# A change to a kernel

A Trainium2 kernel in raw Bass. Each change is traced through the code before it is run; then its result is given, and at the end why.

## The kernel

This version passes the check below. Parts that the changes do not touch are left out, as marked.

~~~python
from contextlib import ExitStack
import concourse.bass as bass
from concourse import mybir
F32, BF16, FP16, I32 = mybir.dt.float32, mybir.dt.bfloat16, mybir.dt.float16, mybir.dt.int32
ALU, ACT, AX = mybir.AluOpType, mybir.ActivationFunctionType, mybir.AxisListType
P = 128
B, S, D = 2, 256, 512
TILES = B * S // P
TPB = S // P
DC = D // P
HEADS, KV, DH = 32, 8, 16
REP = HEADS // KV
QKC = (HEADS + KV) * DH // P
WQ, WK, WV = 0, HEADS * DH, (HEADS + KV) * DH
WALL = (HEADS + 2 * KV) * DH
SET = 8
SETS = HEADS // SET
PAIRS = SET // 2
KROWS = 4 * DH + 2
INTER = 1376
FC = -(-INTER // P)
GU, GD = D // P, INTER // P
MAGIC = 12582912.0
QB = 127.0
LN_EPS = 1e-5
ACT_MIN = 1e-5
PIECES = [(0, 512), (512, 512), (1024, INTER - 1024)]
def fwidth(j):
    return min(P, INTER - j * P)
def down_rows(j):
    if j < 8:
        return j, 8
    if j < 10:
        return 1024 + (j - 8), 2
    return 1280, 1
def gather_units():
    return [("gu", (m, c, p)) for p in range(len(PIECES)) for m in range(2) for c in range(DC)] + \
           [("down", j) for j in range(FC)]
def post_steps(b):
    return [(k, b) for k in ("attn_max", "attn_round", "attn_T", "attn_proj", "attn_ln", "ln_T", "ctx_mm", "ctx_ln", "x2_T")]
LEAD = 6
SLOTS = B * SETS * PAIRS
DOWN_EARLY = 5
DOWN_CUTS = [(0, 4), (4, 8), (8, FC)]
def spread(steps, first, last):
    return [(first + n * (last - first) // len(steps), step) for n, step in enumerate(steps)]
def make_plan():
    plan = [("const", 0), ("wsum", 0), ("ln1", 0), ("xqT", 0), ("xqT", 1), ("wscale", 0), ("ln1", 1), ("xqT", 2), ("xqT", 3),
            ("weights", 0), ("rowscale", 0), ("rowscale", 1), ("indices", 0)]
    plan += [("qk", (b, c)) for b in range(B) for c in (QKC - 1, *range(QKC - 1))] + [("qk_end", 0)]
    plan += [("v", t) for t in range(TILES)] + [("split", 0), ("ints", 0)]
    maxima = [("max", (s, q, pair)) for s in range(B * SETS) for q in range(TPB) for pair in range(PAIRS)]
    def max_steps(first, last):
        out = []
        for kind, (s, q, pair) in maxima[first:last]:
            out.append((kind, (s, q, pair)))
            if pair == PAIRS - 1:
                out.append(("max_end", (s, q)))
                if q == TPB - 1:
                    out.append(("maxT", s))
        return out
    extra = {z: [] for z in range(SLOTS + 1)}
    gather = gather_units()
    gu, down = gather[:6 * 4], gather[6 * 4:]
    half = SLOTS // B
    for z, step in spread(gu, 0, half) + spread(post_steps(0), half + 2, half + 9) + spread(down[:DOWN_EARLY], half, SLOTS):
        extra[z].append(step)
    ffn = [("ffn", (0, j)) for j in range(FC)]
    for z, step in spread(ffn[:6], half + 10, SLOTS):
        extra[z].append(step)
    ffn = ffn[6:]
    down = down[DOWN_EARLY:]
    lead = max_steps(0, 2 * LEAD)
    ctx = [("ctx_prep", (b, c)) for b in range(B) for c in range(2)]
    plan += lead[:4] + ctx[:1] + lead[4:8] + ctx[1:2] + lead[8:12] + [("onehots", 0)] + ctx[2:3] + lead[12:] + ctx[3:] + [("split_end", 0)]
    for z in range(SLOTS):
        ms = max_steps(2 * (z + LEAD), 2 * (z + LEAD) + 2)
        plan += ms[:1] + [("st", (z // 2, z % 2))] + ms[1:]
        e = list(extra[z])
        plan += e[:1]
        if z % 2 == 0 and z >= 2:
            plan += [("pv", z // 2 - 1)]
        if z % PAIRS == 1 and z > PAIRS:
            plan += [("norm", z // PAIRS - 1)]
        plan += e[1:]
        if z in (2, 3):
            plan += [("ctx_sum", z - 2)]
    plan += [("pv", SLOTS // 2 - 1), ("norm", B * SETS - 1)]
    post = post_steps(1)
    fill = ffn + down[:2] + [("down_mm", (0, 0, c)) for c in range(2)] + down[2:4] + [("down_mm", (0, 0, 2)), ("down_out", (0, 0))] + \
        [("down_mm", (0, 1, c)) for c in range(3)] + [("down_out", (0, 1))]
    fill = ffn[:] + [down[0], down[1], down[2], down[3], down[4], down[5]]
    for u in range(TPB):
        fill += [("down_mm", (0, u, c)) for c in range(3)] + [("down_out", (0, u))]
    for n, step in enumerate(post):
        k0, k1 = n * len(fill) // len(post), (n + 1) * len(fill) // len(post)
        plan += [step] + fill[k0:k1]
    plan += [("ffn", (1, j)) for j in range(FC)]
    for u in range(TPB):
        plan += [("down_mm", (1, u, c)) for c in range(3)]
    plan += [("down_out", (1, u)) for u in range(TPB)]
    return plan
def decoder_layer(nc, x, ctx, wT, woT, ln_w, ln_b, qscal, gidx, sc_all, zq_all, qg, qu, qd, cst, shifts, out):
    plan = make_plan()
    with ExitStack() as stack:
        def sb(name, shape, dt):
            return stack.enter_context(nc.sbuf_tensor(name, shape, dt))
        def sem(name):
            return stack.enter_context(nc.semaphore(name))
# ... lines 110 to 139 left out
        ctx_raw = w_gu[:, 0, 0:3, :].rearrange("p c n -> p (c n)")[:, 0:B * DC * D].rearrange(
            "p (b c n) -> p b c n", b=B, c=DC)
        qk_halves = w_up_flat[:, 0:(QKC + 1) * 2 * S // 2].bitcast(FP16).rearrange(
            "p (c a t) -> p c a t", a=2, c=QKC + 1)
        packed = [w_gu[:, m, DC - 1, :].bitcast(I32) for m in range(2)]
        packed_down = sb("packed_down", [P, 3, D], I32)
# ... lines 146 to 156 left out
        ones = sb("ones", [P, P], F32)
        ones16 = sb("ones16", [P, P], BF16)
        rowcode = sb("rowcode", [P, 3, P], F32)
        gix = sb("gix", [P, 19], I32)
# ... lines 161 to 171 left out
        recip = sb("recip", [P, 2, 2, PAIRS], F32)
        scal = sb("scal", [P, 4], F32)
        gate_act = trig
        diag = probs_flat[:, 0:TILES * P].rearrange("p (u t) -> p u t", u=TILES)
        w_abs = probs_flat[:, DC * D:2 * DC * D].rearrange("p (c n) -> p c n", c=DC)
        def tmp16(u):
            return tmp[:, u, 0, 0:D // 2].bitcast(BF16)
        magic = small[:, 0:1]
        half_neg = small[:, 1:2]
        top, mid = small[:, 2:3], small[:, 3:4]
        inv_n = small[:, 4:8]
        wsum = small[:, 8:12]
# ... lines 184 to 186 left out
        inv_s = small[:, 24:26]
# ... lines 188 to 190 left out
        st_bank = stack.enter_context(nc.psum_tensor("st_bank", [P, 4, 512], F32))
        dve_bank = [stack.enter_context(nc.psum_tensor(f"dve_bank{i}", [P, 512], F32)) for i in range(2)]
        pv_bank = stack.enter_context(nc.psum_tensor("pv_bank", [P, 512], F32))
        act_bank = stack.enter_context(nc.psum_tensor("act_bank", [P, 512], F32))
        in_x, in_w, in_wo, in_gb, in_cst, in_s = [sem(f"in_x{b}") for b in range(B)], sem("in_w"), sem("in_wo"), sem("in_gb"), sem("in_cst"), sem("in_s")
        in_ctx, in_q, in_sc, in_qd, in_trig = [sem(f"in_ctx{b}") for b in range(B)], sem("in_q"), sem("in_sc"), sem("in_qd"), sem("in_trig")
# ... lines 197 to 201 left out
        abank_full, abank_done = sem("abank_full"), sem("abank_done")
        wsum_ready, wscale_ready, w_scaled = sem("wsum_ready"), sem("wscale_ready"), sem("w_scaled")
        w_ready = sem("w_ready")
        const_ready = sem("const_ready")
# ... lines 206 to 212 left out
        ctx_step, ctx_ready = sem("ctx_step"), sem("ctx_ready")
# ... lines 214 to 228 left out
        scratch = nc.dram_tensor("qk_scratch", [B, QKC + 1, P, 2, S], FP16, kind="Internal").ap()
# ... lines 230 to 232 left out
        for kind, i in plan:
# ... lines 234 to 236 left out
        def wait_taken(eng, item):
            eng.wait_ge(pair_free[item % 2], item // 2 + 1)
        def wait_exp(eng, n, part):
            wait_taken(eng, st_items["st", (n, part)])
        block = stack.enter_context(nc.Block())
        taken = {}
        n = 0
        for kind, i in plan:
            for item in {"xqT": [i], "v": [i], "onehots": range(3), "maxT": [i], "attn_T": range(TPB),
                         "ln_T": range(TPB), "x2_T": range(TPB)}.get(kind, ()):
                n += 1
                taken[kind, i, item] = n
        def unit_size(unit):
            kind, i = unit
            return (P, PIECES[i[2]][1]) if kind == "gu" else (fwidth(i), D)
        class Ring:
            def __init__(self, slots):
                self.n, self.slots = 0, slots
            def fill(self, eng, free):
                if self.n >= self.slots:
                    eng.wait_ge(free, self.n - self.slots + 1)
                self.n += 1
                return (self.n - 1) % self.slots
            def take(self, eng, full):
                self.n += 1
                eng.wait_ge(full, self.n)
                return (self.n - 1) % self.slots
        class Pairs:
            def __init__(self):
                self.n = 0
            def fill(self, pe):
                if self.n >= 2:
                    pe.wait_ge(pair_free[self.n % 2], self.n // 2)
                self.n += 1
                return (self.n - 1) % 2
            def take(self, eng=None):
                self.n += 1
                if eng is not None:
                    eng.wait_ge(pair_full, self.n)
                return (self.n - 1) % 2
        @block.sync
        def _(sp):
            xt = x.rearrange("b (u p) d -> p (b u) d", p=P)
            sp.dma_start(state[:, 0:TPB, :], xt[:, 0:TPB, :]).then_inc(in_x[0], 16)
            sp.dma_start(gb[:, 0, :], ln_w.partition_broadcast(P)).then_inc(in_gb, 16)
            sp.dma_start(gb[:, 1, :], ln_b.partition_broadcast(P)).then_inc(in_gb, 16)
            sp.dma_start(ident[:, :], cst[:, 0:P]).then_inc(in_cst, 16)
            sp.dma_start(w_raw, wT).then_inc(in_w, 16)
            sp.dma_start(state[:, TPB:, :], xt[:, TPB:, :]).then_inc(in_x[1], 16)
            sp.dma_start(wo_raw, woT).then_inc(in_wo, 16)
            sp.dma_start(trig[:, :, :], cst[:, P:P + 2 * S]).then_inc(in_trig, 16)
            sp.dma_start(scal[:, :], qscal).then_inc(in_s, 16)
            sp.dma_start(shift[:, :], shifts).then_inc(in_s, 16)
            sp.dma_start(gix[:, :], gidx).then_inc(in_s, 16)
            sp.dma_start(zq[96:P, :], zq_all).then_inc(in_sc, 16)
            sp.dma_start(rowcode[:, :, :], cst[:, P + 2 * S:4 * P + 2 * S]).then_inc(in_s, 16)
            halves = 0
            for kind, i in plan:
                if kind == "qk":
                    b, c = i
                    halves += 1
                    sp.wait_ge(halves_ready, halves)
                    n = 2 if c == QKC - 1 else 1
                    sp.dma_start(scratch[b, c:c + n].rearrange("c p a t -> p c (a t)"),
                                 qk_halves[:, c:c + n, :, :].rearrange("p c a t -> p c (a t)")).then_inc(scratch_ready, 16)
                    if halves % QKC == 0:
                        sp.wait_ge(scratch_ready, 16 * halves)
                        for r, a, kc in ((0, 0, QKC - 1), (1, 0, QKC), (2, 1, QKC), (3, 1, QKC - 1)):
                            dst = qk_stack[DH * r:DH * (r + 1), b, :, :]
                            src = scratch[b, :, :, a, :].rearrange("c (j d) t -> d (c j) t", d=DH)
                            sp.dma_start(dst[:, 0:HEADS, :], src[:, 0:HEADS, :]).then_inc(stack_ready[b], 16)
                            sp.dma_start(dst[:, HEADS:, :], src[:, kc * KV:(kc + 1) * KV, :]).then_inc(stack_ready[b], 16)
                if kind == "weights":
                    for b in range(B):
                        sp.dma_start(ctx_raw[:, b, :, :], ctx[:, b, :, :]).then_inc(in_ctx[b], 16)
                if kind == "rowscale" and i == B - 1:
                    sp.wait_ge(w_ready, 2)
                    sp.dma_start(s_f32[0:96, :], sc_all).then_inc(in_sc, 16)
                    sp.dma_start(packed[0], qg).then_inc(in_q, 16)
                    sp.dma_start(packed[1], qu).then_inc(in_q, 16)
                    sp.dma_start(packed_down[:, :, :], qd).then_inc(in_qd, 16)
                if kind == "maxT":
                    s = i
                    sp.wait_ge(abank_done, taken["maxT", s, s])
                    b, h0 = s // SETS, SET * (s % SETS)
                    for a in range(2):
                        sp.dma_start(qk_stack[4 * DH + a:4 * DH + a + 1, b, h0:h0 + SET, :],
                                     maxT[SET * a:SET * (a + 1), s % 2, :]).then_inc(m_stacked[s % 2], 16)
                if kind == "down_out":
                    b, u = i
                    t = TPB * b + u
                    sp.wait_ge(out_ready, t + 1)
                    sp.dma_start(out.rearrange("b (u p) d -> p (b u) d", p=P)[:, t, :],
                                 state[:, t, :]).then_inc(stored, 16)
            sp.wait_ge(stored, 16 * TILES)
        @block.tensor
        def _(pe):
            ring, aring, pairs = Ring(2), Ring(1), Pairs()
            rows = [0]
            def transpose_rows(k):
                rows[0] += 1
                pe.wait_ge(rowq_ready, rows[0])
                aring.fill(pe, abank_done)
                dst = act_bank[:, 0:D // 2].bitcast(BF16)
                src = tmp16(k)
                for c in range(DC):
                    last = pe.transpose(dst[:, c * P:(c + 1) * P], src[:, c * P:(c + 1) * P], ident16[:, :])
                last.then_inc(abank_full, 1)
            for kind, i in plan:
                if kind == "wscale":
                    pe.wait_ge(wsum_ready, 4)
                    k = ring.fill(pe, bank_free)
                    pe.matmul(dve_bank[k][:, 0:4], ones[:, :], wsum, start=True, stop=True).then_inc(bank_full, 1)
                if kind == "xqT":
                    if i == 0:
                        pe.wait_ge(const_ready, 1)
                    transpose_rows(i % TPB)
                if kind == "rowscale":
                    b = i
                    pe.wait_ge(diag_ready, b + 1)
                    k = ring.fill(pe, bank_free)
                    for u in range(TPB):
                        last = pe.matmul(dve_bank[k][:, u * P:(u + 1) * P], ones[:, :], diag[:, TPB * b + u, :], start=True, stop=True)
                    last.then_inc(bank_full, 1)
                if kind == "qk":
                    b, c = i
                    pe.wait_ge(w_ready, 1)
                    pe.wait_ge(abank_done, taken["xqT", TPB * b + TPB - 1, TPB * b + TPB - 1])
                    k = ring.fill(pe, bank_free)
                    for a, w in enumerate((w_q, w_swap)):
                        for kc in range(DC):
# ... lines 368 to 370 left out
                if kind == "v":
                    aring.fill(pe, abank_done)
                    for kc in range(DC):
                        last = pe.matmul(act_bank[:, 0:P], rowT[:, kc, i * P:(i + 1) * P], w_q[:, kc, WV:WALL],
                                         start=(kc == 0), stop=(kc == DC - 1))
                    last.then_inc(abank_full, 1)
                if kind == "ctx_sum":
                    pe.wait_ge(ctx_ready, 2 * (i + 1))
                    k = ring.fill(pe, bank_free)
                    for kc in range(DC):
                        last = pe.matmul(dve_bank[k][:, :], ones16[:, :], ctx_q[:, i, kc, :],
                                         start=(kc == 0), stop=(kc == DC - 1))
                    last.then_inc(bank_full, 1)
                if kind == "onehots":
                    pe.wait_ge(onehotT_ready, 1)
                    for n0 in range(0, 19, 8):
                        aring.fill(pe, abank_done)
                        n1 = min(19, n0 + 8)
                        dst = act_bank[:, :].bitcast(BF16)
                        for n in range(n0, n1):
                            last = pe.transpose(dst[:, (n - n0) * P:(n - n0 + 1) * P], onehotT[:, n, :], ident16[:, :])
                        last.then_inc(abank_full, 1)
                if kind == "max":
                    s, q, pair = i
                    b, h0 = s // SETS, SET * (s % SETS)
                    if i == (SETS * b, 0, 0):
                        pe.wait_ge(stack_ready[b], 16 * 8)
                    k = ring.fill(pe, bank_free)
                    for e in range(2):
                        h = h0 + 2 * pair + e
                        last = pe.matmul(dve_bank[k][:, e * S:(e + 1) * S], qk_stack[0:4 * DH, b, h, q * P:(q + 1) * P],
                                         qk_stack[0:4 * DH, b, HEADS + h // REP, :], start=True, stop=True)
                    last.then_inc(bank_full, 1)
                if kind == "maxT":
                    pe.wait_ge(m_ready, TPB * (i + 1))
                    aring.fill(pe, abank_done)
                    dst = act_bank[:, :].bitcast(FP16)
                    for q in range(TPB):
                        last = pe.transpose(dst[0:2 * SET, q * P:(q + 1) * P],
                                            mhalf[:, q, :, :].rearrange("p a h -> p (a h)"), identh[:, :])
                    last.then_inc(abank_full, 1)
                if kind in ("gu", "down"):
                    if kind == "gu":
                        m, c, piece = i
                        n0, nn = PIECES[piece]
                        col, kk = DC * m + c, P
                        if i == (0, 0, 0):
                            pe.wait_ge(abank_done, taken["onehots", 0, 2])
                            pe.wait_ge(srows_ready, 1)
                            pe.wait_ge(z_ready, 1)
                    else:
                        n0, nn, col, kk = 0, D, 2 * DC + i, fwidth(i)
                    zeros, scales = s_rows[96:P, n0:n0 + nn], s_rows[0:96, n0:n0 + nn]
                    if kind == "down":
                        zeros, scales = (s_rows[rows_, 0:8 * P].rearrange("p (v i) -> p v i", i=P)[:, :, 0:D // 8]
                                         for rows_ in (slice(96, P), slice(0, 96)))
                    n = units.index((kind, i))
                    a = pairs.fill(pe)
                    pe.matmul(st_bank[0:kk, 2 * a, 0:nn], onehot[96:P, col, 0:kk], zeros,
                              start=True, stop=False, tile_position=(96, 0))
                    pe.matmul(st_bank[0:kk, 2 * a + 1, 0:nn], onehot[0:96, col, 0:kk], scales, start=True, stop=True)
                    pe.wait_ge(nib_ready, n + 1)
                    pe.matmul(st_bank[0:kk, 2 * a, 0:nn], ident16[0:kk, 0:kk], nib16[0:kk, n % 2, 0:nn],
                              start=False, stop=True).then_inc(pair_full, 1)
                if kind == "st":
                    n, part = i
                    s, kc = n // TPB, n % TPB
                    b, h0 = s // SETS, SET * (s % SETS)
                    if kc == 0 and part == 0:
                        pe.wait_ge(m_stacked[s % 2], 32 * (s // 2 + 1))
                    a = pairs.fill(pe)
                    for e in range(2):
                        h = h0 + 2 * (2 * part + e)
                        last = pe.matmul(st_bank[:, 2 * a + e, :], qk_stack[0:KROWS, b, HEADS + h // REP, kc * P:(kc + 1) * P],
                                         qk_stack[0:KROWS, b, h:h + 2, :], start=True, stop=True)
                    last.then_inc(pair_full, 1)
                if kind == "pv":
# ... lines 448 to 450 left out
                    if n == 0:
                        pe.wait_ge(abank_done, taken["v", TILES - 1, TILES - 1])
                    if kc == 0 and s >= 1:
                        pe.wait_ge(oT_ready, s)
# ... lines 455 to 474 left out
                if kind == "attn_proj":
                    for u in range(TPB):
                        t = TPB * i + u
                        pe.wait_ge(w_ready, 2)
                        pe.wait_ge(abank_done, taken["attn_T", i, u])
                        k = ring.fill(pe, bank_free)
                        for kc in range(DC):
# ... lines 482 to 487 left out
                if kind == "ctx_mm":
                    for u in range(TPB):
                        t = TPB * i + u
                        pe.wait_ge(abank_done, taken["ln_T", i, u])
                        k = ring.fill(pe, bank_free)
                        for kc in range(DC):
                            last = pe.matmul(dve_bank[k][:, 0:1], rowT[:, kc, t * P:(t + 1) * P], ones16[:, 0:1],
                                             start=(kc == 0), stop=(kc == DC - 1))
                        last.then_inc(bank_full, 1)
# ... lines 497 to 500 left out
                        last.then_inc(bank_full, 1)
                if kind == "x2_T":
                    for u in range(TPB):
                        t = TPB * i + u
                        pe.wait_ge(x2_ready, t + 1)
                        aring.fill(pe, abank_done)
                        for c in range(DC):
                            last = pe.transpose(act_bank[:, c * P:(c + 1) * P], state[:, t, c::DC], ident[:, :])
                        last.then_inc(abank_full, 1)
                if kind == "ffn":
                    b, j = i
                    if j == 0:
                        pe.wait_ge(abank_done, taken["x2_T", b, TPB - 1])
                    if j % 4 == 0:
                        pe.wait_ge(wgu_ready, 2 * DC * (j // 4 + 1))
# ... lines 516 to 522 left out
                if kind == "down_mm":
# ... lines 524 to 529 left out
                    if cut == 0 and b == 0:
                        if u == 0:
                            pe.wait_ge(oT_ready, B * SETS)
                        else:
                            pe.wait_ge(down_free, u)
                    if cut == 0 and b > 0:
                        down_k = ring.fill(pe, bank_free)
                    bank = dve_bank[down_k] if b > 0 else pv_bank
                    for j in range(j0, j1):
                        w = fwidth(j)
                        last = pe.matmul(bank[:, :], hT[0:w, j, u * P:(u + 1) * P], w_down[j][0:w, :],
                                         start=(j == 0), stop=(j == FC - 1))
                    if j1 == FC:
                        last.then_inc(bank_full if b > 0 else down_full, 1)
        @block.scalar
        def _(act):
            aring, pairs = Ring(1), Pairs()
            counts = {"norm": 0}
            def scale_rows(src):
                for u in range(TPB):
                    counts["norm"] += 1
                    act.wait_ge(norm_ready, counts["norm"])
                    act.activation(tmp[:, u, 1, :], src(u), ACT.Copy, scale=amax[:, u, 2:3]).then_inc(scaled_ready, 1)
            def evacuate_rows(t):
                aring.take(act, abank_full)
                act.activation(rowT[:, :, t * P:(t + 1) * P],
                               act_bank[:, 0:D // 2].bitcast(BF16).rearrange("p (c t) -> p c t", c=DC),
                               ACT.Copy).then_inc(abank_done, 1)
            def cast(n):
                kk, nn = unit_size(units[n])
                act.wait_ge(unpacked, n + 1)
                if n >= 2:
                    wait_taken(act, st_items[units[n - 2]])
                act.activation(nib16[0:kk, n % 2, 0:nn], nibbles[0:kk, n % 2, 0:nn], ACT.Copy).then_inc(nib_ready, 1)
            for kind, i in plan:
# ... lines 565 to 572 left out
                if kind == "wscale":
                    act.wait_ge(wscale_ready, 1)
                    for n, (a, e) in enumerate(((WQ, WK), (WK, WV), (WV, WALL))):
                        last = act.activation(w_raw[:, :, a:e], w_raw[:, :, a:e], ACT.Copy, scale=wscale[:, n:n + 1])
                    last.then_inc(w_scaled, 1)
                    act.activation(wo_raw, wo_raw, ACT.Copy, scale=wscale[:, 3:4]).then_inc(w_scaled, 1)
                if kind == "ln1":
                    scale_rows(lambda u: tmp[:, u, 0, :])
                if kind == "xqT":
                    evacuate_rows(i)
                if kind == "qk":
                    b, c = i
                    n = qk_steps.index(i)
                    act.wait_ge(turned_ready, n + 1)
                    if b >= 1:
                        act.wait_ge(scratch_ready, 16 * QKC * b)
                    if c == QKC - 1:
                        act.activation(qk_halves[:, c + 1, 1, :], tmp[:, n % 2, 1, 0:S], ACT.Copy)
                    act.activation(qk_halves[:, c, 0, :], tmp[:, n % 2, 1, 0:S], ACT.Copy).then_inc(high_ready, 1)
                if kind == "v":
                    aring.take(act, abank_full)
                    act.wait_ge(vscale_ready, i // TPB + 1)
                    act.wait_ge(v_cleared, 1)
                    act.activation(v_rows[:, i, :, 0:DH], act_bank[:, 0:P].rearrange("p (g d) -> p g d", g=KV),
                                   ACT.Copy, scale=row_s[:, i, 1:2]).then_inc(abank_done, 1)
                if kind == "ctx_prep":
                    b, part = i
                    raw, quantised = (m[:, b, 2 * part:2 * part + 2, :] for m in (ctx_raw, ctx_q))
                    act.wait_ge(in_ctx[b], 16)
                    n = 3 * (2 * b + part)
                    act.wait_ge(const_ready, 2)
                    act.activation(raw, raw, ACT.Relu, scale=inv_s[:, 1:2], bias=scal[:, 3:4]).then_inc(ctx_step, 1)
                    act.wait_ge(ctx_step, n + 1)
                    act.activation(raw, raw, ACT.Identity, bias=magic).then_inc(ctx_step, 1)
                    act.wait_ge(ctx_step, n + 2)
                    act.activation(raw, raw, ACT.Relu, scale=-1.0, bias=top).then_inc(ctx_step, 1)
                    act.wait_ge(ctx_step, n + 3)
                    act.activation(quantised, raw, ACT.Identity, scale=-1.0, bias=mid).then_inc(ctx_ready, 1)
                if kind == "onehots":
                    for n0 in range(0, 19, 8):
                        aring.take(act, abank_full)
                        n1 = min(19, n0 + 8)
                        act.activation(onehot[:, n0:n1, :],
                                       act_bank[:, :].bitcast(BF16).rearrange("p (k r) -> p k r", r=P)[:, 0:n1 - n0, :],
                                       ACT.Copy).then_inc(abank_done, 1)
                if kind == "split":
                    act.wait_ge(in_sc, 32)
                    act.activation(s_rows[0:32, :], s_f32[0:32, :], ACT.Copy).then_inc(s_split, 1)
                    act.activation(s_part[0:96, :], s_f32[0:96, :], ACT.Copy).then_inc(s_split, 1)
                if kind == "split_end":
                    act.wait_ge(s_rest_ready, 1)
                    act.activation(s_rows[32:64, :], s_rest[32:64, :], ACT.Copy).then_inc(s_split, 1)
                    act.activation(s_part[64:96, :], s_rest[64:96, :], ACT.Copy).then_inc(s_split, 1)
                    cast(0)
                if kind in ("gu", "down"):
                    n = units.index((kind, i))
                    kk, nn = unit_size(units[n])
                    a = pairs.take(act)
                    act.activation(nib16[0:kk, n % 2, 0:nn], st_bank[0:kk, 2 * a, 0:nn], ACT.Copy).then_inc(centred_ready, 1)
                    if n + 1 < len(units):
                        cast(n + 1)
                if kind == "maxT":
                    s = i
                    aring.take(act, abank_full)
                    if s >= 2:
                        act.wait_ge(m_stacked[s % 2], 32 * (s // 2))
                    act.activation(maxT[:, s % 2, :], act_bank[0:2 * SET, 0:S // 2].bitcast(FP16), ACT.Copy).then_inc(abank_done, 1)
                if kind == "st":
                    n, part = i
                    if n >= 2 and part == 0:
                        act.wait_ge(probs_used, n - 1)
                    a = pairs.take(act)
                    act.activation(probs[:, n % 2, part * 4 * S:(part + 1) * 4 * S],
                                   st_bank[:, 2 * a:2 * a + 2, :].rearrange("p a n -> p (a n)"),
                                   ACT.Exp).then_inc(pair_free[a], 1)
# ... lines 648 to 655 left out
                if kind in ("attn_T", "ln_T"):
                    for u in range(TPB):
                        evacuate_rows(TPB * i + u)
                if kind == "x2_T":
                    for u in range(TPB):
                        t = TPB * i + u
                        aring.take(act, abank_full)
                        act.activation(x2T[:, :, t * P:(t + 1) * P],
                                       act_bank[:, :].rearrange("p (c t) -> p c t", c=DC), ACT.Copy).then_inc(abank_done, 1)
                if kind == "ffn":
                    b, j = i
# ... lines 667 to 671 left out
                    act.activation(gate_act[0:w, n % 2, :], st_bank[0:w, 2 * a, 0:S], ACT.Tanh,
                                   scale=0.5).then_inc(tanh_ready, 1)
        @block.gpsimd
        def _(pool):
            n = 0
            steps = [0]
            def done(ins):
                steps[0] += 1
                ins.then_inc(pool_step, 1)
                pool.wait_ge(pool_step, steps[0])
            done(pool.memset(v_rows[:, :, :, :], 0.0))
            done(pool.memset(qk_stack[4 * DH:KROWS, :, HEADS:, :], -1.0))
            pool.memset(v_rows[:, :, :, DH:DH + 1], 1.0).then_inc(v_cleared, 1)
            pool.wait_ge(v_cleared, 1)
            pool.wait_ge(const_ready, 1)
            for kind, i in plan:
                if kind in ("ln1", "attn_proj", "ctx_mm") or (kind == "down_out"):
                    for u in range(1 if kind == "down_out" else TPB):
                        u = i[1] if kind == "down_out" else u
                        n += 1
                        pool.wait_ge(var_ready, n)
                        pool.tensor_tensor(rstd[:, u:u + 1], mv[:, u, 2:3], half_neg, ALU.pow).then_inc(rstd_ready, 1)
                        pool.wait_ge(rstd_ready, n)
                if kind == "indices":
                    pool.wait_ge(in_s, 64)
                    f = gixf
                    done(pool.tensor_copy(f[:, 0, :], gix[:, :]))
                    gu_cols, d_cols = slice(0, 2 * DC), slice(2 * DC, 19)
                    for cols, g in ((gu_cols, GU), (d_cols, GD)):
                        done(pool.tensor_scalar(f[:, 1, cols], f[:, 0, cols], 0.0, float(g), ALU.is_lt, ALU.mult))
                    done(pool.tensor_tensor(f[:, 2, :], f[:, 0, :], f[:, 1, :], ALU.add))
                    for cols, g in ((gu_cols, GU), (d_cols, GD)):
                        done(pool.tensor_scalar(f[:, 0, cols], f[:, 2, cols], 0.0, float(g - 1), ALU.max, ALU.min))
                    for k in range(19):
                        done(pool.tensor_scalar(onehotT[:, k, :], rowcode[:, 0 if k < DC else 1 if k < 2 * DC else 2, :],
                                                f[:, 0, k:k + 1], None, ALU.is_equal))
                    pool.sem_inc(onehotT_ready, 1)
                if kind == "split":
                    pool.wait_ge(s_split, 2)
                    pool.tensor_tensor(s_rest[0:96, :], s_f32[0:96, :], s_part[0:96, :], ALU.subtract).then_inc(s_rest_ready, 1)
                    pool.wait_ge(s_rest_ready, 1)
                if kind == "ints":
                    pool.wait_ge(z_ints_ready, 1)
                    z = z_int[96:P, :, :]
                    for dst, src in ((s_rows[96:P, 0:1024].rearrange("p (v i) -> p v i", v=8), z[:, :, 0:128]),
                                     (s_rows[96:P, 1024:1280].rearrange("p (c i r) -> p r c i", c=2, r=4),
                                      z[:, :, 128:160].rearrange("p (r c) i -> p r c i", c=2)),
                                     (s_rows[96:P, 1280:INTER].rearrange("p (i v) -> p v i", v=8), z[:, :, 160:172])):
                        done(pool.tensor_scalar(dst, src, -1.0, -1.0, ALU.mult, ALU.add))
                    pool.sem_inc(z_ready, 1)
                if kind == "split_end":
                    pool.wait_ge(s_split, 4)
                    pool.tensor_tensor(s_rows[64:96, :], s_rest[64:96, :], s_part[64:96, :], ALU.subtract).then_inc(srows_ready, 1)
                    pool.wait_ge(srows_ready, 1)
        @block.vector
        def _(dve):
            ring = Ring(2)
            steps, lns, scaled = [0], [0], [0]
            def link(*instructions):
                for ins in instructions:
                    steps[0] += 1
                    ins.then_inc(dve_step, 1)
                dve.wait_ge(dve_step, steps[0])
            def statistics(tiles):
                link(*[dve.bn_stats(stats[:, t % TPB, 0:6], state[:, t, :]) for t in tiles])
                link(*[dve.bn_aggr(mv[:, t % TPB, 0:2], stats[:, t % TPB, 0:6]) for t in tiles])
                for t in tiles:
                    dve.tensor_scalar(mv[:, t % TPB, 2:3], mv[:, t % TPB, 1:2], LN_EPS, None, ALU.add).then_inc(var_ready, 1)
                lns[0] += len(tiles)
            def normalise(tiles):
                dve.wait_ge(rstd_ready, lns[0])
                link(*[dve.tensor_scalar(state[:, t, :], state[:, t, :], mv[:, t % TPB, 0:1], rstd[:, t % TPB:t % TPB + 1],
                                         ALU.subtract, ALU.mult) for t in tiles])
            def unpack(n):
                kind, i = units[n]
                kk, nn = unit_size(units[n])
                if kind == "gu":
                    m, c, piece = i
                    n0 = PIECES[piece][0]
                    src, amount = packed[m][:, n0:n0 + nn], 4 * c
                else:
                    part = 0 if i < 8 else 1 if i < 10 else 2
                    src, amount = packed_down[0:kk, part, :], 4 * (i - (0, 8, 10)[part])
                dve.tensor_scalar(nibbles[0:kk, n % 2, 0:nn], src, amount, 15, ALU.logical_shift_right,
                                  ALU.bitwise_and).then_inc(unpacked, 1)
            def quantise_rows(tiles, src):
                link(*[dve.tensor_reduce(amax[:, u, 0:1], src(u), AX.X, ALU.max, apply_absolute_value=True) for u in range(TPB)])
                link(*[dve.tensor_scalar(row_s[:, t, 0:1], amax[:, u, 0:1], ACT_MIN, 1.0 / QB, ALU.max, ALU.mult)
                       for u, t in enumerate(tiles)])
            for kind, i in plan:
# ... lines 762 to 769 left out
                if kind == "wscale":
# ... lines 771 to 782 left out
                    dve.scalar_tensor_tensor(out=ss_off12, in0=ss_off1, scalar=float(D), in1=off2,
                                             op0=ALU.mult, op1=ALU.mult).then_inc(const_ready, 1)
                if kind == "weights":
                    for b in range(B):
# ... lines 787 to 799 left out
                if kind == "ln1":
# ... lines 801 to 805 left out
                    if b >= 1:
                        dve.wait_ge(abank_done, taken["xqT", TPB * b - 1, TPB * b - 1])
                    link(*[dve.scalar_tensor_tensor(out=tmp[:, u, 1, :], in0=state[:, t, :], scalar=mv[:, u, 0:1],
                                                    in1=gb[:, 0, :], op0=ALU.subtract, op1=ALU.mult)
# ... lines 810 to 823 left out
                if kind == "rowscale":
# ... lines 825 to 829 left out
                    dve.sem_inc(bank_free, 1)
                if kind in ("qk", "qk_end"):
                    n = qk_steps.index(i) if kind == "qk" else len(qk_steps)
                    if kind == "qk":
                        b, c = i
                        k = ring.take(dve, bank_full)
                        fold = k_fold if c == QKC - 1 else wmean[:, 0:1]
                        rot = tmp[:, n % 2, 0, :]
                        dve.scalar_tensor_tensor(out=rot, in0=dve_bank[k][:, :], scalar=fold,
                                                 in1=trig_s[:, b, :, :].rearrange("p a t -> p (a t)"),
                                                 op0=ALU.mult, op1=ALU.mult).then_inc(bank_free, 1)
                    if n >= 1:
                        _, c = qk_steps[n - 1]
                        dve.wait_ge(high_ready, n)
                        low = [dve.tensor_tensor(qk_halves[:, c, 1, :], tmp[:, (n - 1) % 2, 1, 0:S], qk_halves[:, c, 0, :],
                                                 ALU.subtract)]
                        if c == QKC - 1:
                            low.append(dve.tensor_tensor(qk_halves[:, c + 1, 0, :], tmp[:, (n - 1) % 2, 1, 0:S],
                                                         qk_halves[:, c, 0, :], ALU.subtract))
                        for ins in low[:-1]:
                            link(ins)
                        low[-1].then_inc(halves_ready, 1)
                    if kind == "qk":
                        dve.wait_ge(bank_free, ring.n)
                        if n >= 2:
                            dve.wait_ge(halves_ready, n - 1)
                        dve.tensor_tensor(tmp[:, n % 2, 1, 0:S], rot[:, 0:S], rot[:, S:2 * S], ALU.add).then_inc(turned_ready, 1)
                if kind == "ctx_sum":
                    b = i
                    if b == 0:
                        dve.wait_ge(halves_ready, len(qk_steps))
                    k = ring.take(dve, bank_full)
                    dve.tensor_scalar(corr[:, b, :], dve_bank[k][:, :], ss_off1, ss_off12, ALU.mult, ALU.add).then_inc(bank_free, 1)
                if kind == "ints":
                    dve.wait_ge(in_sc, 32)
                    link(*[dve.tensor_scalar(z_int[96:P, j, :], zq[96:P, :], 4 * j, 15, ALU.logical_shift_right,
                                             ALU.bitwise_and) for j in range(8)])
                    dve.sem_inc(z_ints_ready, 1)
                    dve.wait_ge(in_q, 32)
                    dve.wait_ge(in_qd, 16)
                    link(*[dve.tensor_scalar(packed[m], packed[m], shift[:, 0:1], None, ALU.logical_shift_right) for m in range(2)],
                         dve.tensor_scalar(packed_down[:, 1, :], packed_down[:, 1, :], shift[:, 1:2], None, ALU.logical_shift_right),
                         dve.tensor_scalar(packed_down[:, 2, :], packed_down[:, 2, :], shift[:, 2:3], None, ALU.logical_shift_right))
                if kind == "split_end":
                    unpack(0)
                    unpack(1)
                    dve.wait_ge(scratch_ready, 16 * QKC * B)
                    dve.wait_ge(ctx_ready, 2 * B)
                    dve.wait_ge(abank_done, taken["onehots", 0, 2])
                if kind == "max":
                    s, q, pair = i
                    k = ring.take(dve, bank_full)
                    dve.tensor_reduce(mrow[:, q, 0, 2 * pair:2 * pair + 2],
                                      dve_bank[k][:, :].rearrange("p (e k) -> p e k", e=2), AX.X, ALU.max).then_inc(bank_free, 1)
                if kind == "max_end":
                    s, q = i
                    dve.wait_ge(bank_free, ring.n)
                    if s >= 1:
                        dve.wait_ge(abank_done, taken["maxT", s - 1, s - 1])
                    link(dve.tensor_copy(mhalf[:, q, 0, :], mrow[:, q, 0, :]))
                    dve.tensor_tensor(mhalf[:, q, 1, :], mrow[:, q, 0, :], mhalf[:, q, 0, :], ALU.subtract).then_inc(m_ready, 1)
                    dve.wait_ge(m_ready, TPB * s + q + 1)
                if kind in ("gu", "down"):
                    n = units.index((kind, i))
                    kk, nn = unit_size(units[n])
                    if kind == "gu":
                        m, c, piece = i
                        dst = w_gu[:, m, c, PIECES[piece][0]:PIECES[piece][0] + nn]
                    else:
                        dst = w_down[i][0:kk, :]
                    if kind == "down" and i == DOWN_EARLY:
                        wait_exp(dve, SLOTS // 2 - 1, 0)
                        wait_exp(dve, SLOTS // 2 - 1, 1)
                    item = st_items[kind, i]
                    a = item % 2
                    dve.wait_ge(centred_ready, n + 1)
                    link(dve.tensor_tensor(dst, nib16[0:kk, n % 2, 0:nn], st_bank[0:kk, 2 * a + 1, 0:nn], ALU.mult))
                    dve.sem_inc(pair_free[a], 1)
                    dve.sem_inc(wgu_ready if kind == "gu" else wd_ready, 1)
                    if n + 2 < len(units):
                        unpack(n + 2)
                if kind == "norm":
                    s = i
                    b, h0 = s // SETS, SET * (s % SETS)
                    k = ring.take(dve, bank_full)
                    o = dve_bank[k][:, :].rearrange("p (q e r d) -> p q e r d", q=TPB, e=2, r=PAIRS)
                    link(*[dve.reciprocal(recip[:, q, :, :], o[:, q, :, :, DH]) for q in range(TPB)])
                    pieces = []
                    for q in range(TPB):
# ... lines 919 to 944 left out
                if kind == "attn_ln":
                    tiles = range(TPB * b, TPB * b + TPB)
                    normalise(tiles)
                    link(*[dve.tensor_scalar(tmp[:, u, 1, :], state[:, t, :], inv_s[:, 0:1], scal[:, 1:2], ALU.mult, ALU.add)
                           for u, t in enumerate(tiles)])
                    link(*[dve.tensor_scalar(tmp[:, u, 1, :], tmp[:, u, 1, :], 0.0, 255.0, ALU.max, ALU.min) for u in range(TPB)])
# ... lines 951 to 983 left out
                if kind == "down_out":
                    b, u = i
                    t = TPB * b + u
                    if b == 0:
                        dve.wait_ge(down_full, u + 1)
                        src, freed = pv_bank, down_free
                    else:
                        src, freed = dve_bank[ring.take(dve, bank_full)], bank_free
                    row = state[:, t, :].rearrange("p (i v) -> p v i", v=8)
                    dve.tensor_tensor(row, row, src[:, :].rearrange("p (v i) -> p v i", v=8), ALU.add).then_inc(freed, 1)
                    dve.wait_ge(freed, u + 1 if b == 0 else ring.n)
                    statistics([t])
                    normalise([t])
                    dve.sem_inc(out_ready, 1)
def kernel(**inputs):
# ... lines 999 to 1002 left out
    def pack(m):
        return np.ascontiguousarray(m.reshape(-1, P, m.shape[1]).transpose(1, 0, 2))
    part = np.arange(P)
# ... lines 1006 to 1057 left out
    args = [nc.dram_tensor(n, v.shape, mybir.dt.from_np(v.dtype), kind="ExternalInput").ap() for n, v in arrays.items()]
    out = nc.dram_tensor("out", (B, S, D), F32, kind="ExternalOutput").ap()
# ... lines 1060 to 1063 left out
~~~

## The check

Each version is built for the chip and then run in the instruction-level simulator with its race detector on. The run must end, and the outputs must be finite and agree with the reference within bounds. A version can fail by a data race, a semaphore race, a deadlock, NaN or inf, wrong values, a read of memory that it has not written, or a refusal by the build. The simulator fills memory that was never written with NaN and refuses most reads of bytes that still belong to an earlier tile. The race detector takes semaphore waits and drains, with what follows from them, as order. Queue order serves between TensorE's matmuls and transposes, except in the row-tile case below; on another engine it does not order a compute instruction's write after an earlier compute instruction's read, whatever the distance. It also counts as data races, when nothing orders them, two engines on one PSUM bank and 32-partition quadrant, reads included; two matmuls from different row tiles of one tiling mode into one bank and quadrant; and two Pool instructions in which different Q7 cores both read or both write the same 16 partitions, the cores being counted from each operand's start partition. A wait on an engine's compute instruction covers its earlier compute instructions. Most reads of SBUF or PSUM bytes last written under another tensor's name are refused, padding included.

## Change 1, to the kernel above

~~~diff
--- before.py
+++ after.py
@@ -44,10 +44,19 @@
 DOWN_CUTS = [(0, 4), (4, 8), (8, FC)]
 def spread(steps, first, last):
     return [(first + n * (last - first) // len(steps), step) for n, step in enumerate(steps)]
+def W(n):
+    return [("warm", n)] if n else []
 def make_plan():
     plan = [("const", 0), ("wsum", 0), ("ln1", 0), ("xqT", 0), ("xqT", 1), ("wscale", 0), ("ln1", 1), ("xqT", 2), ("xqT", 3),
             ("weights", 0), ("rowscale", 0), ("rowscale", 1), ("indices", 0)]
-    plan += [("qk", (b, c)) for b in range(B) for c in (QKC - 1, *range(QKC - 1))] + [("qk_end", 0)]
+    ctx = [("ctx_op", (b, part, k)) for b in range(B) for part in range(2) for k in range(4)]
+    for b in range(B):
+        for c in (QKC - 1, *range(QKC - 1)):
+            plan += [("qk", (b, c))]
+            if (b, c) != (0, QKC - 1):
+                plan += ctx[:1]
+                ctx = ctx[1:]
+    plan += [("qk_end", 0)]
     plan += [("v", t) for t in range(TILES)] + [("split", 0), ("ints", 0)]
     maxima = [("max", (s, q, pair)) for s in range(B * SETS) for q in range(TPB) for pair in range(PAIRS)]
     def max_steps(first, last):
@@ -71,20 +80,22 @@
     ffn = ffn[6:]
     down = down[DOWN_EARLY:]
     lead = max_steps(0, 2 * LEAD)
-    ctx = [("ctx_prep", (b, c)) for b in range(B) for c in range(2)]
-    plan += lead[:4] + ctx[:1] + lead[4:8] + ctx[1:2] + lead[8:12] + [("onehots", 0)] + ctx[2:3] + lead[12:] + ctx[3:] + [("split_end", 0)]
+    plan += lead[:3] + [("onehots", 0)] + lead[3:6] + [("split_end", 0)] + lead[6:]
     for z in range(SLOTS):
         ms = max_steps(2 * (z + LEAD), 2 * (z + LEAD) + 2)
-        plan += ms[:1] + [("st", (z // 2, z % 2))] + ms[1:]
+        plan += ms[:1] + [("st", (z // 2, z % 2))] + W(3) + ms[1:] + W(2)
         e = list(extra[z])
-        plan += e[:1]
+        plan += e[:1] + W(2)
         if z % 2 == 0 and z >= 2:
             plan += [("pv", z // 2 - 1)]
         if z % PAIRS == 1 and z > PAIRS:
             plan += [("norm", z // PAIRS - 1)]
-        plan += e[1:]
-        if z in (2, 3):
-            plan += [("ctx_sum", z - 2)]
+        plan += e[1:] + W(2)
+        if z < 7:
+            plan += ctx[:1]
+            ctx = ctx[1:]
+        if z in (8, 9):
+            plan += [("ctx_sum", z - 8)]
     plan += [("pv", SLOTS // 2 - 1), ("norm", B * SETS - 1)]
     post = post_steps(1)
     fill = ffn + down[:2] + [("down_mm", (0, 0, c)) for c in range(2)] + down[2:4] + [("down_mm", (0, 0, 2)), ("down_out", (0, 0))] + \
@@ -332,7 +343,7 @@
         @block.tensor
         def _(pe):
             ring, aring, pairs = Ring(2), Ring(1), Pairs()
-            rows = [0]
+            rows, wide = [0], [False]
             def transpose_rows(k):
                 rows[0] += 1
                 pe.wait_ge(rowq_ready, rows[0])
@@ -343,6 +354,14 @@
                     last = pe.transpose(dst[:, c * P:(c + 1) * P], src[:, c * P:(c + 1) * P], ident16[:, :])
                 last.then_inc(abank_full, 1)
             for kind, i in plan:
+                if kind == "warm":
+                    if wide[0]:
+                        pe.wait_ge(abank_done, aring.n)
+                        wide[0] = False
+                    for _ in range(i):
+                        pe.matmul(act_bank[:, 384:512], ones16[:, :], ones16[:, :], start=True, stop=True)
+                if kind in ("onehots", "x2_T"):
+                    wide[0] = True
                 if kind == "wscale":
                     pe.wait_ge(wsum_ready, 4)
                     k = ring.fill(pe, bank_free)
@@ -595,19 +614,22 @@
                     act.wait_ge(v_cleared, 1)
                     act.activation(v_rows[:, i, :, 0:DH], act_bank[:, 0:P].rearrange("p (g d) -> p g d", g=KV),
                                    ACT.Copy, scale=row_s[:, i, 1:2]).then_inc(abank_done, 1)
-                if kind == "ctx_prep":
-                    b, part = i
+                if kind == "ctx_op":
+                    b, part, k = i
                     raw, quantised = (m[:, b, 2 * part:2 * part + 2, :] for m in (ctx_raw, ctx_q))
-                    act.wait_ge(in_ctx[b], 16)
-                    n = 3 * (2 * b + part)
-                    act.wait_ge(const_ready, 2)
-                    act.activation(raw, raw, ACT.Relu, scale=inv_s[:, 1:2], bias=scal[:, 3:4]).then_inc(ctx_step, 1)
-                    act.wait_ge(ctx_step, n + 1)
-                    act.activation(raw, raw, ACT.Identity, bias=magic).then_inc(ctx_step, 1)
-                    act.wait_ge(ctx_step, n + 2)
-                    act.activation(raw, raw, ACT.Relu, scale=-1.0, bias=top).then_inc(ctx_step, 1)
-                    act.wait_ge(ctx_step, n + 3)
-                    act.activation(quantised, raw, ACT.Identity, scale=-1.0, bias=mid).then_inc(ctx_ready, 1)
+                    if k == 0:
+                        act.wait_ge(in_ctx[b], 16)
+                        act.wait_ge(const_ready, 2)
+                    else:
+                        act.wait_ge(ctx_step, 3 * (2 * b + part) + k)
+                    if k == 0:
+                        act.activation(raw, raw, ACT.Relu, scale=inv_s[:, 1:2], bias=scal[:, 3:4]).then_inc(ctx_step, 1)
+                    if k == 1:
+                        act.activation(raw, raw, ACT.Identity, bias=magic).then_inc(ctx_step, 1)
+                    if k == 2:
+                        act.activation(raw, raw, ACT.Relu, scale=-1.0, bias=top).then_inc(ctx_step, 1)
+                    if k == 3:
+                        act.activation(quantised, raw, ACT.Identity, scale=-1.0, bias=mid).then_inc(ctx_ready, 1)
                 if kind == "onehots":
                     for n0 in range(0, 19, 8):
                         aring.take(act, abank_full)
@@ -874,7 +896,6 @@
                     unpack(0)
                     unpack(1)
                     dve.wait_ge(scratch_ready, 16 * QKC * B)
-                    dve.wait_ge(ctx_ready, 2 * B)
                     dve.wait_ge(abank_done, taken["onehots", 0, 2])
                 if kind == "max":
                     s, q, pair = i
~~~

### Trace

Step 1. The hunks, in order.
- `W(n)` is new and yields `("warm", n)` plan entries.
- The qk part of the plan: `ctx_prep` is split into sixteen `ctx_op` steps, one after each qk step but the first. These touch `ctx_raw` (a view of `w_gu`), `ctx_q`, `ctx_step` and `ctx_ready`.
- The lead part: `onehots` and `split_end` move earlier among the max steps.
- The slot loop: warm steps are added, the remaining `ctx_op` steps sit at z < 7, and `ctx_sum` moves from z = 2, 3 to z = 8, 9.
- PE: the flag `wide` and the warm matmuls into `act_bank[:, 384:512]`.
- ACT: `ctx_prep` becomes `ctx_op`, with the same four activations.
- DVE: `dve.wait_ge(ctx_ready, 2 * B)` leaves `split_end`.

Step 2. How many ctx steps land where? QKC = 40*16/128 = 5, so there are 10 qk steps and 9 of them carry a `ctx_op`. The list runs b, part, k. Entries 0 to 7 are all of b = 0, and entry 8 is (1,0,0). Entries 9 to 15 are (1,0,1), (1,0,2), (1,0,3), (1,1,0) to (1,1,3), placed at z = 0 to 6. All 16 are used; the counts agree.

Step 3. Do the `ctx_op` waits keep their values? For k > 0 the wait is `3 * (2 * b + part) + k`. For (0,0,1) that is 1, for (0,0,3) it is 3, for (1,0,1) it is 7, for (1,1,3) it is 12. Three increments of `ctx_step` come per group, and the old waits were n+1, n+2, n+3 with the same n. The values match. `const_ready` at 2 is raised by DVE, the printed raise being in `wscale`, before qk in the plan. The `in_ctx` loads are issued by the sync queue in `weights`, ahead of its qk waits. No cycle shows here.

Step 4. Does `ctx_sum` at z = 8, 9 still find its data? PE waits `ctx_ready, 2 * (i + 1)`: 2 for b = 0, 4 for b = 1. The fourth increment comes from (1,1,3) at z = 6 on ACT, before z = 9. `corr` is consumed in the context-LN part, whose DVE lines are left out; `post_steps(0)` begins at z = 18, after z = 9. The order is kept on the DVE queue as far as printed, and nothing blocks.

Step 5. What did the removed `dve.wait_ge(ctx_ready, 2 * B)` guard? `ctx_raw` is `w_gu[:, 0, 0:3, :]` flattened, the first B*DC*D = 4096 columns of 3*1376 = 4128. So b = 0 holds columns 0 to 2047, and b = 1 holds 2048 to 4095: part 0 is 2048 to 3071, part 1 is 3072 to 4095. The allocation of `w_gu` is left out, but `packed` and `PIECES` use rows of INTER elements. DVE writes the gathered weights into the same tensor: `dst = w_gu[:, m, c, PIECES[piece][0]:...]`. The old wait put every such write behind all ctx work.

Step 6. Which gu units fall before the ctx steps end? `spread(gu, 0, half)` has 24 units over 16 slots, slot = n*16//24. Units 0 and 1 go to z = 0, unit 2 to z = 1, unit 3 to z = 2, units 4 and 5 to z = 2 and 3. The order of units is piece, then m, then c, so unit 2 is (m 0, c 2, piece 0). It covers flat columns 2*1376 = 2752 to 3263. That overlaps b = 1 part 0 (2752 to 3071) and part 1 (3072 to 3263).

Step 7. Units 0 and 1 for comparison: columns 0 to 511 and 1376 to 1887. Both lie in b = 0, whose ctx work came during qk on ACT. DVE's write waits `centred_ready, n + 1`, raised by ACT at a later step, and a wait on an engine's compute instruction covers its earlier compute instructions. Those two are ordered.

Step 8. Unit 2 at z = 1: ACT runs its centring activation and raises `centred_ready` to 3. Then, later in the same slot, ACT runs `ctx_op` (1,0,2), which reads and writes `raw` at 2048 to 3071. After it come (1,0,3) at z = 2 and (1,1,0) to (1,1,3) at z = 3 to 6. DVE at z = 1 waits only for `centred_ready` at 3, then writes `dst` over 2752 to 3263. Is there any DVE wait on `ctx_step` or `ctx_ready` left? The printed DVE code has none. ACT in turn waits only on `ctx_step` before (1,0,2), which does not order DVE's write.
So two engines write the same SBUF bytes with nothing between them: a race. The values suffer too: (1,1,*) would process a weight tile where context should be for 3072 to 3263, and `w_gu[:, 0, 2, ...]` itself would be overwritten by Relu results.

Step 9. The warm matmuls: `pe.matmul(act_bank[:, 384:512], ones16[:, :], ones16[:, :], ...)`. Both operands are BF16 [128,128] in SBUF, the output is 128 F32 columns in one bank: legal. `ones16` is written by lines left out, but is used by the passing code. What holds PE off `act_bank` while ACT reads it? Only `wide`, set by `onehots` and `x2_T`, and cleared after one wait.

Step 10. First warm, at z = 0: `wide` is True from `onehots`, so PE waits `abank_done, aring.n`. The lead holds 12 max steps; the first 8 complete s = 0, so `maxT` 0 is already in `aring.n`. This one waits for all fills, and the flag becomes False.

Step 11. At z = 1: `max_steps(14, 16)` gives max (1,1,2), max (1,1,3), `max_end` (1,1), `maxT` 1. Thus `ms[1:]` ends with `maxT` 1 and `W(2)` follows at once. PE transposes into `act_bank[0:16, ...]` and raises `abank_full`; ACT then reads `act_bank[0:2 * SET, 0:S // 2]` on partitions 0 to 15. PE's next instructions are two warm matmuls to all 128 partitions of that bank with no wait, since `wide` is False. The disjoint columns 384 to 511 do not help: the Trainium skill's PSUM page states that a collision is by bank and 32-partition quadrant, whichever columns are touched. Quadrant 0 is shared by a TensorE write and a ScalarE read, unordered. This is a second race, independent of the unseen `w_gu` allocation.

Step 12. Would the warm `start=True` spoil a group? It clears written-bits of the whole bank, but PE is in order and each `act_bank` accumulation in `v` finishes before the first warm. Transposed data at columns 0 to 255 stays, since bits are cleared and data is not. No wrong value from that.

Step 13. Hang check on the moved lead: `split_end` on DVE waits `scratch_ready` and `taken["onehots", 0, 2]`, and `onehots` now precedes it after three max steps on every queue. `taken` follows plan order, so its numbers move along. ACT's `maxT` take order matches PE's fill order. The run appears able to proceed.

Step 14. Weighing. The bank conflict of step 11 is present on every schedule as an unordered pair, at z = 1. The `w_gu` overlap of step 8 is also unordered in the same slot. Wrong values would follow from the second, but the races come first. The forecast is a data race.

Verdict before the run: it fails with a data race (chance of passing: 3 in 100).

### Result

The version failed with a data race.

~~~text
PsumBankConflict: PSUM bank conflict (core 0): Activation READ(act_bank) and the earlier PE WRITE(act_bank) both use PSUM bank 7, partitions 0-31, and nothing orders them: the earlier instruction is PE instruction #213 and engine Activation is only synchronized with PE instructions through #194.
Prior Instruction I-442 :  PE Matmult out=[dt.float32@act_bank_set+384:[[512, 128], [1, 128]]] in=[dt.bfloat16@ones16_set:[[128, 128], [1, 128]], dt.bfloat16@ones16_set:[[128, 128], [1, 128]]] start_tensor_calc=True stop_tensor_calc=True tile_size=(128, 128) tile_position=(0, 0) 
Current Instruction I-1826 : ACT Activation wait:S[abank_full]>=13 out=[dt.float16@maxT_set+256:[[512, 16], [1, 256]]] in=[dt.float16@act_bank_set:[[1024, 16], [1, 256]], 0, 1, 0] func=ActivationFunctionType.Copy  update:S[abank_done]++1
~~~

## Trying a fix

Step 11 found it: `abank_full` at 13 counts four `xqT`, four `v`, three `onehots`, and `maxT` 0 and 1, and `act_bank_set+384` is a warm matmul. Every warm needs `abank_done`. Step 8's `w_gu` overlap needs its DVE wait and earlier context steps.

~~~diff
--- before.py
+++ after.py
@@ -81,5 +81,5 @@
     down = down[DOWN_EARLY:]
     lead = max_steps(0, 2 * LEAD)
-    plan += lead[:3] + [("onehots", 0)] + lead[3:6] + [("split_end", 0)] + lead[6:]
+    plan += lead[:3] + [("onehots", 0)] + ctx + lead[3:6] + [("split_end", 0)] + lead[6:]
     for z in range(SLOTS):
         ms = max_steps(2 * (z + LEAD), 2 * (z + LEAD) + 2)
@@ -92,7 +92,4 @@
             plan += [("norm", z // PAIRS - 1)]
         plan += e[1:] + W(2)
-        if z < 7:
-            plan += ctx[:1]
-            ctx = ctx[1:]
         if z in (8, 9):
             plan += [("ctx_sum", z - 8)]
@@ -344,5 +341,5 @@
         def _(pe):
             ring, aring, pairs = Ring(2), Ring(1), Pairs()
-            rows, wide = [0], [False]
+            rows = [0]
             def transpose_rows(k):
                 rows[0] += 1
@@ -356,11 +353,7 @@
             for kind, i in plan:
                 if kind == "warm":
-                    if wide[0]:
-                        pe.wait_ge(abank_done, aring.n)
-                        wide[0] = False
+                    pe.wait_ge(abank_done, aring.n)
                     for _ in range(i):
                         pe.matmul(act_bank[:, 384:512], ones16[:, :], ones16[:, :], start=True, stop=True)
-                if kind in ("onehots", "x2_T"):
-                    wide[0] = True
                 if kind == "wscale":
                     pe.wait_ge(wsum_ready, 4)
@@ -897,4 +890,5 @@
                     unpack(1)
                     dve.wait_ge(scratch_ready, 16 * QKC * B)
+                    dve.wait_ge(ctx_ready, 2 * B)
                     dve.wait_ge(abank_done, taken["onehots", 0, 2])
                 if kind == "max":
~~~

Each warm now follows ACT's last read of `act_bank`, and the next `abank_full` covers the warms. The seven remaining context steps precede `split_end`, where DVE waits for all four `ctx_ready` increments before writing `w_gu`. Both waits look back in plan order, so neither should deadlock. The main risk is an unseen alias of `ctx_q`, whose first half is still written during `qk` and which is now read at slots 8 and 9. Chance of passing: 82 in 100.

The patched version passed the check.

The run confirms the patch as a whole, its two waits and the moved context steps together; no hunk was tested alone, and the patched version was not run on a chip. It cures the bank conflict. The exact `w_gu` columns rest on a left-out allocation. Given up are warms beside ACT's `act_bank` copies and the slot-loop place of seven context steps, which now precede `split_end`. DVE's restored wait precedes its gathered writes; its shifts of `packed`, a part of `w_gu` outside `ctx_raw`, come earlier, in `ints`. By the printed lines the restored wait could stand later, before gathered unit (0, 0, 0).

## Why change 1 failed

The deciding rule is the check's, and the Trainium skill's PSUM page agrees: two engines on one bank and 32-partition quadrant need order, whatever the columns. Before the change, each printed later write to `act_bank` passed `aring.fill(pe, abank_done)`. On a chip, if the two overlapped in time, a TensorE write against a ScalarE read raises `PSUM_COLLISION` and mostly gives the reader wrong data, as the skill's page measured; this kernel was not run there.

The trace in hindsight. Step 11 decided it: `wide` is already False after `maxT` 1, and nothing else holds the warms. The matmul that the message cites lies 19 PE instructions after the last one that ACT is ordered behind. If waits are not numbered, it is likely the first warm after the second max step of z = 2, a later one than the two that step 11 names, with the same cause.

The recount of steps 2 and 6 holds: nine `ctx_op` steps in the qk part, seven in the slots, unit 2 at z = 1.

No run showed the second race of steps 5 to 8, because the first stopped the check. `ctx_raw` is a view of `w_gu`, but the exact columns rest on a left-out shape. The patched version orders those writes by finishing the context steps before `split_end` and restoring DVE's wait. Restoring the wait alone, with context steps still in the slots, would block DVE there while later ACT steps need DVE: a deadlock.

To carry over. When an instruction is added on a PSUM bank that another engine also uses, check that semaphores, directly or by what follows from them, order it against that engine's accesses to the same quadrants, both the latest before it and the next after it, for every kind of step that uses the bank; disjoint columns in the same bank and quadrant are no protection.
